# A change to a kernel

A Trainium2 kernel in raw Bass. Each change is traced through the code before it is run; then its result is given, and at the end why.

## The inputs

The reference program's inputs, by name, type and shape:

~~~text
x: float32 [1250, 512]
src: int32 [20000]
dst: int32 [20000]
edge_attr_4: float32 [20000, 4]
edge_attr_8: float32 [20000, 8]
L0_gnn_Wq: float32 [512, 512]
L0_gnn_Wk: float32 [512, 512]
L0_gnn_Wv: float32 [512, 512]
L0_gnn_Wo: float32 [512, 512]
L0_gnn_ln1_g: float32 [512]
L0_gnn_ln1_b: float32 [512]
L0_gnn_ln2_g: float32 [512]
L0_gnn_ln2_b: float32 [512]
L0_gnn_W1: float32 [512, 256]
L0_gnn_b1: float32 [256]
L0_gnn_W2: float32 [256, 512]
L0_gnn_b2: float32 [512]
L0_ffn_gate_w: float32 [8, 512]
L0_ffn_gate_b: float32 [8]
L0_ffn_w1: float32 [8, 512, 2048]
L0_ffn_b1: float32 [8, 2048]
L0_ffn_w2: float32 [8, 2048, 512]
L0_ffn_b2: float32 [8, 512]
L1_gnn_W_up0: float32 [128, 128]
L1_gnn_W_up1: float32 [128, 128]
L1_gnn_W_mlp1: float32 [8, 64]
L1_gnn_W_mlp2: float32 [64, 64]
L1_gnn_W_mlp3: float32 [64, 64]
L1_gnn_W_mlp4: float32 [64, 512]
L1_gnn_W_out0: float32 [256, 128]
L1_gnn_W_out1: float32 [256, 128]
L1_ffn_Wr_sp: float32 [512, 8]
L1_ffn_br_sp: float32 [8]
L1_ffn_Wr_fq: float32 [512, 8]
L1_ffn_br_fq: float32 [8]
L1_ffn_Ws1: float32 [512, 256]
L1_ffn_bs1: float32 [256]
L1_ffn_Ws2: float32 [256, 512]
L1_ffn_bs2: float32 [512]
L1_ffn_W1_sp: float32 [8, 512, 256]
L1_ffn_b1_sp: float32 [8, 256]
L1_ffn_W2_sp: float32 [8, 256, 512]
L1_ffn_b2_sp: float32 [8, 512]
L1_ffn_W1_fq: float32 [8, 512, 256]
L1_ffn_b1_fq: float32 [8, 256]
L1_ffn_W2_fq: float32 [8, 256, 512]
L1_ffn_b2_fq: float32 [8, 512]
~~~

## The kernel

This version passes the check below. Parts that the changes do not touch are left out, as marked.

~~~python
import math
from contextlib import ExitStack
import concourse.bass as bass
from concourse import mybir
F32 = mybir.dt.float32
F16 = mybir.dt.float16
F32R = mybir.dt.float32r
I32 = mybir.dt.int32
U32 = mybir.dt.uint32
ALU = mybir.AluOpType
ACT = mybir.ActivationFunctionType
X_AXIS = mybir.AxisListType.X
NODES, DIM, EDGES = 1250, 512, 20000
P = 125
TILES = NODES // P
KC = DIM // 128
HEADS, DK = 8, 64
LANES, EPP = 128, 1
HALFB, BLOCKS, REGIONS, REGION, CRING = 64, 2 * TILES, 4, 1024, 12
# ... lines 20 to 23 left out
BATCH = 16
# ... lines 25 to 34 left out
CHUNKS = [(0, 512), (512, 512), (1024, NODES - 1024)]
EXPERTS = 8
CAP0 = int(1.2 * NODES / EXPERTS)
ROWS0 = CAP0 + 1
SPLIT = 32
HALF0 = ROWS0 // 2
HALF0_PARTS = ((0, HALF0 // 16 * 16), (HALF0 // 16 * 16, HALF0))
# ... lines 42 to 47 stand in the diff
BANKS = ("sp", "fq")
SILU_2MOM = 1.679177
# ... lines 50 to 52 left out
        self.engine, self.done, self.n = engine, done, 0
# ... lines 54 to 57 left out
def gnn_moe_gnn_moe(nc, I, out):
# ... lines 59 to 63 left out
    def tile_in(stack):
        return lambda name, shape, dt=F32: stack.enter_context(nc.sbuf_tensor(fresh(name), shape, dt))
    def bank_in(stack):
        return lambda name, shape, dt=F32: stack.enter_context(nc.psum_tensor(fresh(name), shape, dt))
    finished = []
    def sems_in(stack):
        def allocate(*names):
            handles = [nc.alloc_semaphore(name=fresh(n)) for n in names]
            stack.callback(finished.extend, handles)
            return handles
        return allocate
# ... lines 75 to 80 left out
    def dram(name, shape, dt=F32):
        return nc.dram_tensor(name, shape, dt, kind="Internal").ap()
    rec_dram = dram("rec_dram", (SLOTS, REC))
# ... lines 84 to 91 stand in the diff
        sb = tile_in(top)
        X = sb("X", [P, TILES, DIM])
        FT = sb("FT", [128, KC, NODES])
        ident = sb("ident", [128, 128])
# ... lines 96 to 102 stand in the diff
        low = sb("low", [128, GROUPS])
        def front(KT, V, turnI, spotI, endI):
            with ExitStack() as st:
# ... lines 106 to 108 left out
                consts, blanked, fill_ready, filled = sems_in(st)("consts_ready", "tails_blank", "fill_ready", "rec_filled")
# ... lines 110 to 112 left out
                stats_done, root_done, applied, turned, turned_moved = sems_in(st)(
                    "ln_stats", "ln_root", "ln_applied", "x_turned", "turned_moved")
                done, moved, upper_moved, v_moved = sems_in(st)(
# ... lines 116 to 127 left out
                base, grp = sb("base", [LANES, BLOCKS]), sb("grp", [LANES, BLOCKS])
# ... lines 129 to 148 left out
                jobs = [(which, j, c0, cn) for which in range(2) for j in range(KC) for c0, cn in CHUNKS]
# ... lines 150 to 155 left out
                with nc.Block() as block:
                    @block.sync
                    def _(sp):
# ... lines 159 to 172 left out
                        sp.dma_start(X[0:120], x_rows[0:120]).then_inc(x_in, 16)
                        sp.dma_start(X[120:P], x_rows[120:P]).then_inc(x_in, 16)
                        for i, name in enumerate(("L0_gnn_Wq", "L0_gnn_Wk", "L0_gnn_Wv")):
# ... lines 176 to 181 stand in the diff
                            sp.wait_ge(moved, (j + 1) * len(CHUNKS))
                            for half in range(2):
# ... lines 184 to 186 left out
                        sp.wait_ge(zeroed, zeros_in)
                    @block.gpsimd
                    def _(pool):
# ... lines 190 to 198 left out
                        nc.gpsimd.memset(tiny[:], EPS)
                        nc.gpsimd.iota(numbers[:], pattern=[[1, GROUPS]], base=0, channel_multiplier=0,
# ... lines 201 to 207 stand in the diff
                        nc.gpsimd.affine_select(out=ident[:], in_=ident[:], compare_op=ALU.not_equal, fill=1.0,
                                                base=0, pattern=[[-1, 128]], channel_multiplier=1)
                        nc.gpsimd.affine_select(out=earlier[:], in_=earlier[:], compare_op=ALU.is_ge, fill=1.0,
                                                base=0, pattern=[[1, 128]], channel_multiplier=-1).then_inc(consts, 1)
                        pool.wait_ge(consts, 2)
# ... lines 213 to 393 left out
                mv = sb("mv", [P, TILES, 2])
# ... lines 395 to 440 left out
        def turning(stack, src, dst, chunks, ready=None):
            chunks = chunks or [lambda t, k=k: src[:, t, 128 * k:128 * (k + 1)] for k in range(KC)]
            ps = bank_in(stack)("ps", [128, 4, 512])
            turned, moved = sems_in(stack)("turned", "moved")
# ... lines 445 to 614 left out
                S = sb("S", [P, 2, NODES])
# ... lines 616 to 677 left out
                        def step(r, par, h, earlier, after):
                            i = 2 * r + par
                            n = HEADS * i + h
                            if after >= 2:
                                pe.wait_ge(masked, n + 2)
                                ahead = (HEADS * par + h + 2) // HEADS
                                scores(ahead % 2, (h + 2) % HEADS, r + 1 + ahead // 2)
                            if earlier >= 2:
                                if h % 2 == 0:
                                    pe.wait_ge(copied, 2 * n)
                                if h == 2:
                                    pe.wait_ge(normed, i + 1)
                                values(par if h >= 2 else 1 - par, (h // 2 - 1) % PAIRS, h % 2)
                                if h == 1:
                                    spread_inverse(1 - par, i)
                            if after >= 1:
                                pe.wait_ge(copied, 2 * (n + 1))
                                pe.wait_ge(probs_ready, n + 2)
                                turn((h + 1) % HEADS)
# ... lines 697 to 739 left out
                        def step(r, par, h, earlier, after):
                            i = 2 * r + par
                            n = HEADS * i + h
                            if after >= 2:
                                dve.wait_ge(turned, 2 * (n + 1))
                                ahead = (HEADS * par + h + 2) // HEADS
                                mask(n + 2, ahead % 2, (h + 2) % HEADS, r + 1 + ahead // 2)
                            if h == 1 and earlier >= 2:
                                normalise(i - 1, 1 - par)
                            if after >= 1:
                                if earlier >= 3:
                                    dve.wait_ge(valued, pairs_before(r, par, h))
                                copy(n + 1, h + 1)
                            if h == 3 and i + 1 < TILES:
                                deepen(i + 1)
                            if h == HEADS - 1:
                                dve.wait_ge(probs_ready, n + 1)
                                nc.vector.reciprocal(rz[:], z[:, par, :]).then_inc(inverse, 1)
                                nc.vector.tensor_scalar(has[:], mx[:, par, h:h + 1], 1e20, None, ALU.is_lt).then_inc(inverse, 1)
                                dve.wait_ge(inverse, 3 * i + 2)
                                nc.vector.tensor_scalar(rz_wide[:], rz[:].unsqueeze(2).to_broadcast([P, HEADS, DK]),
                                                        has[:], None, ALU.mult).then_inc(inverse, 1)
# ... lines 762 to 784 left out
                        def step(r, par, h, earlier, after):
                            n = 2 * HEADS * r + HEADS * par + h
                            if h == 1 and earlier >= 2:
                                lift(2 * r + par - 1, 1 - par)
                            if after >= 2:
                                ahead = (HEADS * par + h + 2) // HEADS
                                exp(n + 2, ahead % 2, (h + 2) % HEADS)
                            if after >= 1:
                                if earlier >= 3:
                                    act.wait_ge(valued, pairs_before(r, par, h))
                                copy(n + 1, h + 1)
# ... lines 796 to 813 left out
                mixed, stats1, root1, steps, normed1 = sems_in(st)("mixed", "stats1", "root1", "steps", "normed1")
# ... lines 815 to 826 left out
                st6, mv = sb("st6", [P, 3, 6]), sb("mv", [P, 3, 2, 2])
# ... lines 828 to 1100 left out
        def edge_layers(stack, inputs, banks):
# ... lines 1102 to 1136 left out
            def on_act(act, step):
# ... lines 1138 to 1141 left out
                if stage == 0:
                    used = REC * cols // 64
                    nc.scalar.activation(fT[0:used, x, :], banks[x][0:used, 0:128], ACT.Copy).then_inc(out[x], 1)
                else:
                    if stage == 3 and batch >= 4:
                        act.wait_ge(stored[batch % 4], 16 * (batch // 4))
                    dst = (h1[:, x, 0:cols], h2[:, x, 0:cols], h3[:, batch % 4, 0:cols])[stage - 1]
                    nc.scalar.activation(dst, banks[x][:, 0:cols], ACT.Silu, scale=scales[stage - 1]).then_inc(out[x], 1)
            def store(sp, batch):
                cols = 64 * min(8, ETILES - 8 * batch)
                sp.wait_ge(out[batch % 2], 4 * (batch // 2) + 4)
                sp.dma_start(h3_dram[:, 512 * batch:512 * batch + cols], h3[:, batch % 4, 0:cols]).then_inc(stored[batch % 4], 16)
            def all_stored(sp):
# ... lines 1155 to 1161 stand in the diff
                    "place_steps", "nodes_numbered", "w8_ready", "turned", "first_out", "second_out", "compared", "ranked")
                upper_in, lower_in, unit_in, rows_in, owned, own_ready, bases_ready, slot_steps, sent = sems_in(st)(
                    "upper_in", "lower_in", "unit_in", "rows_in", "owned", "own_ready", "bases_ready", "slot_steps", "rows_sent")
                idxF = sb("idxF", [P, TILES, 2])
                oh = sb("oh", [P, 2, TILES, EXPERTS])
                w8, tmp, routed = (sb("w8", [P, TILES, EXPERTS]), sb("tmp", [P, TILES, EXPERTS]),
                                   sb("routed", [P, TILES, EXPERTS]))
# ... lines 1169 to 1179 stand in the diff
                ps = pb("ps", [128, 2, 2048])
                wide = [P, TILES, EXPERTS]
                OWN = 1280
                layer_pe, layer_act, store_hidden, all_stored = edge_layers(st, edges, [ps[:, x, 1536:2048] for x in range(2)])
                LAYERS = 8 * -(-ECHUNKS // 2)
                FIRST, SECOND = 8, 24
                with nc.Block() as block:
                    @block.sync
                    def _(sp):
# ... lines 1189 to 1195 stand in the diff
                        column = zeros[:SPLIT + EXPERTS, 0:1]
                        nc.gpsimd.tensor_copy(unit[:], column.to_broadcast([SPLIT + EXPERTS, EXPERTS]))
                        nc.gpsimd.tensor_copy(w8T[:], column.to_broadcast([SPLIT + EXPERTS, NODES])).then_inc(zeroed, 1)
# ... lines 1199 to 1205 stand in the diff
                            step(nc.gpsimd.tensor_tensor(mine, parts[:, t, :, 0], parts[:, t, :, 1], ALU.add))
                            step(nc.gpsimd.tensor_tensor(mine, mine, parts[:, t, :, 2], ALU.add))
                            step(nc.gpsimd.tensor_scalar(kept[:, t, :], mine, CAP0 - 0.5, None, ALU.is_lt))
                            step(nc.gpsimd.tensor_tensor(mine, mine, base[:, t, :], ALU.add))
# ... lines 1210 to 1212 left out
                            for c in range(2):
                                pool.indirect_dma_start(
                                    out=xin0, out_offset=bass.IndirectOffsetOnAxis(ap=slot_in[:, t, c:c + 1], axis=0),
                                    in_=N[:, t, :], in_offset=None).then_inc(sent, 16)
                        pool.wait_ge(sent, 16 * 2 * TILES)
# ... lines 1218 to 1224 stand in the diff
                        for c in range(2):
                            step(nc.vector.tensor_tensor(oh[:, c], e8, idxF[:, :, c:c + 1].to_broadcast(wide), ALU.is_equal))
# ... lines 1227 to 1232 left out
                        dve.sem_inc(w8_ready, 1)
                        dve.wait_ge(zeroed, 1)
                        for first in (0, SPLIT):
                            rows = slice(first, first + EXPERTS)
                            nc.vector.tensor_copy(unit[rows, :], ident[rows, rows]).then_inc(unit_in, 1)
                        dve.wait_ge(numbered, 1)
                        step(nc.vector.tensor_copy(nodeF[:], node[:]))
# ... lines 1240 to 1245 stand in the diff
                                                w8T[0:EXPERTS, :].bitcast(F32).rearrange("e (t n) -> e t n", n=P), ALU.subtract
                                                ).then_inc(lower_in, 1)
                        for c, copied in enumerate((first_out, second_out)):
# ... lines 1249 to 1255 left out
                        dve.sem_inc(own_ready, 1)
                        for n in range(2 * TILES):
# ... lines 1258 to 1261 left out
                            if t > 0:
                                nc.vector.tensor_scalar(junk[:, n % 2, 0:P * t], full[:, 0:P * t], mine, None, ALU.is_ge, ALU.add,
                                                        accum_out=parts[:, t, c, 0:1])
                            nc.vector.tensor_scalar(junk[:, n % 2, P * t:NODES], full[:, P * t:NODES], mine, None,
                                                    ALU.is_gt, ALU.add, accum_out=parts[:, t, c, 1:2])
# ... lines 1267 to 1279 stand in the diff
                            layer_pe(pe, step)
# ... lines 1281 to 1283 left out
                        for c in range(2):
# ... lines 1285 to 1288 left out
                            last.then_inc(turned, 1)
# ... lines 1290 to 1314 left out
                    def _(act):
# ... lines 1316 to 1322 left out
                        act.wait_ge(zeroed, 2)
                        nc.scalar.activation(by_tile(w8T[0:EXPERTS, :]), row_of_tiles(0), ACT.Copy).then_inc(upper_in, 1)
                        nc.scalar.activation(by_tile(ohT[0:EXPERTS, 0, :]), row_of_tiles(1), ACT.Copy).then_inc(first_out, 1)
                        act.wait_ge(turned, 2)
                        nc.scalar.activation(by_tile(ohT[0:EXPERTS, 1, :]), row_of_tiles(1), ACT.Copy).then_inc(second_out, 1)
                        for step in range(FIRST, LAYERS):
                            layer_act(act, step)
        def fill_zeros(sp, target, zeroed):
# ... lines 1331 to 1337 stand in the diff
            def program(pool):
                for t in range(TILES):
                    for c in range(choices):
                        pool.indirect_dma_start(
                            out=target, out_offset=bass.IndirectOffsetOnAxis(ap=slots[:, t, c:c + 1], axis=0),
                            in_=src[:, t, :], in_offset=None).then_inc(sent, 16)
                pool.wait_ge(sent, 16 * TILES * choices)
            return program
        def first_weights(stack):
            sb = tile_in(stack)
            W1, W2 = sb("W1_0", [128, KC, HID0]), sb("W2_0", [128, MC0, DIM])
            w1_loaded, w2_loaded, b_loaded = sems_in(stack)("w1_loaded0", "w2_loaded0", "b_loaded")
            b1raw, b2raw = sb("b1raw", [EXPERTS * MC0, 128]), sb("b2raw", [EXPERTS * KC, 128])
            def load(sp):
# ... lines 1352 to 1356 left out
        def experts0(first):
            with ExitStack() as st:
                sb, pb = tile_in(st), bank_in(st)
# ... lines 1360 to 1376 stand in the diff
                hid = sb("hid", [128, MC0, ROWS0])
                hid_ps, y_ps, turn_ps = pb("hid_ps", [128, 4, 512]), pb("y_ps", [128, 2, 512]), pb("turn_ps", [128, 2, 512])
                with nc.Block() as block:
                    def load_rows(sp, e, b):
                        rows = xin0[bass.ds(e * ROWS0, ROWS0), :].rearrange("(c p) d -> p c d", p=HALF0)
                        for p0, p1 in HALF0_PARTS:
                            sp.dma_start(xe[b][p0:p1], rows[p0:p1]).then_inc(x_loaded[b], 16)
# ... lines 1384 to 1390 left out
                    def _(sp):
# ... lines 1392 to 1395 left out
                        with sp.Fori(0, EXPERTS // 2 - 1) as r:
# ... lines 1397 to 1427 stand in the diff
                        nc.tensor.transpose(y_ps[:, 0, 0:EXPERTS * MC0], b1raw[:], ident[:])
                        nc.tensor.transpose(y_ps[:, 1, 0:EXPERTS * KC], b2raw[:], ident[:EXPERTS * KC, :EXPERTS * KC]
                                            ).then_inc(b_turned, 1)
                        pe.wait_ge(b_ready, 2)
                        pe.sem_inc(back_moved, 2)
                        def turn(r, b):
                            e = 2 * r + b
                            pe.wait_ge(x_loaded[b], 32 * (r + 1))
                            for c in range(2):
                                if not (isinstance(r, int) and e == 0):
                                    pe.wait_ge(back_moved, 2 * (e - 1) + c + 1)
# ... lines 1439 to 1486 left out
                    def _(act):
# ... lines 1488 to 1491 left out
                        def rows_in(e):
                            for c in range(2):
                                act.wait_ge(x_turned, 2 * e + c + 1)
                                nc.scalar.activation(xT[:, :, HALF0 * c:HALF0 * (c + 1)],
                                                     turn_ps[:, c, 0:KC * HALF0].rearrange("p (k n) -> p k n", k=KC),
                                                     ACT.Copy).then_inc(x_moved, 1)
                        def hidden(e):
                            for m in range(MC0):
                                act.wait_ge(hid_done, MC0 * e + m + 1)
                                nc.scalar.activation(hid[:, m, :], hid_ps[:, m % 4, 0:ROWS0], ACT.Gelu,
                                                     bias=b1T[:, bass.ds(e * MC0 + m, 1)]).then_inc(hid_moved, 1)
                        rows_in(0)
                        with act.Fori(0, EXPERTS - 1) as e:
                            hidden(e)
                            rows_in(e + 1)
# ... lines 1507 to 1557 stand in the diff
                def turn(t):
                    pe.wait_ge(normed, t + 1)
                    if t >= 1:
                        pe.wait_ge(moved, t)
# ... lines 1562 to 1564 left out
                    last.then_inc(turned, 1)
                def mix(t):
                    pe.wait_ge(moved, t + 1)
# ... lines 1568 to 1579 left out
            def on_act(act):
# ... lines 1581 to 1608 left out
            def on_dve(dve, between):
                step = Chain(dve, steps)
                def scale(t):
                    dve.wait_ge(root_done, t + 1)
# ... lines 1613 to 1636 stand in the diff
            LOOPS = (len(SIZES) - 1) // 2
            OHY, SUMS, LAG = 4, 4, 2
            with ExitStack() as st:
# ... lines 1640 to 1643 left out
                arrived = sems_in(st)(*[f"rows_arrived{t}" for t in range(BATCH)])
                h3_in = sems_in(st)("hidden_in0", "hidden_in1")
                (w_loaded, w_scaled, cleared, local, weighed, products, summed, taken, idx_ready, numbered, one_hots, weighted,
                 tick) = sems_in(st)(
# ... lines 1648 to 1654 left out
                rows = sb("rows", [128, BATCH, DIM])
                lane = sb("lane", [128, HALFB])
                oh, ohy = sb("oh", [128, 2, BATCH, HALFB]), sb("ohy", [128, OHY, 4, HALFB])
# ... lines 1658 to 1664 stand in the diff
                        for par in range(2):
# ... lines 1666 to 1672 left out
                with nc.Block() as block:
# ... lines 1674 to 1680 stand in the diff
                        for c in range(ECHUNKS):
                            if c == 2:
                                store_rows(sp)
# ... lines 1684 to 1688 left out
                    def _(pool):
# ... lines 1690 to 1696 stand in the diff
                            nc.gpsimd.tensor_copy(idx[:, par, 0:tiles], srcI[:, bass.ds(BATCH * g, tiles)]).then_inc(idx_ready, 1)
                            pool.wait_ge(idx_ready, g + 2)
                            pool.sem_inc(tick, 1)
                            for t in range(tiles):
                                pool.wait_ge(products, BATCH * g + t + 1)
                                pool.sem_inc(tick, 1)
                                pool.indirect_dma_start(
                                    out=rows[:, t, :], out_offset=None, in_=up_dram,
                                    in_offset=bass.IndirectOffsetOnAxis(ap=idx[:, par, t:t + 1], axis=0)
                                ).then_inc(arrived[t], 16)
                        rounds(pool, gather)
                    @block.tensor
                    def _(pe):
# ... lines 1710 to 1718 left out
                        def sum_tile(t):
                            first, last_of = t % EPP == 0, t % EPP == EPP - 1
# ... lines 1721 to 1753 left out
                    def _(act):
                        def work(g, par, tiles):
                            act.wait_ge(one_hots, g + 1)
                            act.sem_inc(tick, 1)
                            for t in range(tiles):
                                act.wait_ge(summed, BATCH * g + t + 1 + BATCH - OHY)
                                act.sem_inc(tick, 1)
                                for i in range(4):
                                    last = nc.scalar.activation(ohy[:, t % OHY, i, :], oh[:, par, t, :], ACT.Copy,
# ... lines 1763 to 1769 stand in the diff
                        rounds(act, work)
                    @block.vector
                    def _(dve):
# ... lines 1773 to 1787 left out
                        def between(t):
                            if t < 2:
                                first = CLEARED_BY_DVE + 2 * t
                                nc.vector.memset(MSG[:, first:first + 2, :], 0.0).then_inc(cleared, 1)
                            elif t == LATE:
                                dve.wait_ge(recs_loaded, 16)
                                nc.vector.tensor_copy(srcI[:], RECS[:, :, 0]).then_inc(idx_ready, 1)
                                nc.vector.memset(local_dst[:, GROUPS:, :], -1.0)
                                nc.vector.tensor_tensor(local_dst[:, 0:GROUPS], RECS[:, :, 1].rearrange("p (g t) -> p g t", t=EPP),
                                                        low[:].unsqueeze(2).to_broadcast([128, GROUPS, EPP]), ALU.subtract
                                                        ).then_inc(local, 1)
                            elif t == LATE + 1:
                                dve.wait_ge(w_loaded, 32)
                                nc.vector.tensor_scalar(W4[:], W4[:], SILU_2MOM / math.sqrt(EHID), None, ALU.mult).then_inc(w_scaled, 1)
                                dve.wait_ge(w_scaled, 1)
                                nc.vector.tensor_scalar(W4[:, 384:512], W4[:, 384:512], 1 / math.sqrt(3), None, ALU.mult
                                                        ).then_inc(w_scaled, 1)
                            elif t == LATE + 2:
                                dve.wait_ge(numbered, 1)
                                dve.wait_ge(local, 1)
                                mark(0, 0, BATCH)
# ... lines 1809 to 1853 left out
                st6, mv = sb("st6", [P, TILES, 6]), sb("mv", [P, TILES, 2])
# ... lines 1855 to 2127 left out
        def bank_weights(stack, bank, up=None):
# ... lines 2129 to 2139 left out
        def tile_biases(stack, expertI):
            RING = 5
# ... lines 2142 to 2159 left out
        def experts1(expertI, first, space, N_rows, slots_of_second, biases, picks, result):
            STORES = 3
# ... lines 2162 to 2177 left out
                added, result_stored = sems_in(st)("added", "result_stored")
# ... lines 2179 to 2221 left out
                    def fetch(pool, bank, t, dst, done):
                        source, slots, _ = picks[bank]
                        pool.indirect_dma_start(out=dst, out_offset=None, in_=source,
                                                in_offset=bass.IndirectOffsetOnAxis(ap=slots(t), axis=0)).then_inc(done, 16)
# ... lines 2226 to 2352 left out
        with ExitStack() as attention:
            sb1 = tile_in(attention)
# ... lines 2355 to 2361 left out
            attend(KT, V, LA, FT, QS, tiles_scored, q_split, stage, split)
# ... lines 2363 to 2382 stand in the diff
                top_of, slots = sb2("top_of", [P, 2 * TILES]), sb2("slots", [128, 2 * TILES], I32)
                expertI = sb2("expertI", [P, 2 * TT1], I32)
                biases, load_first_biases = tile_biases(ffn, expertI)
                N = MSG[:P, 0:TILES, :]
                tail(MSG, N, top_of, slots, expertI, load_first_bank, load_first_biases)
                picks = [(yout1[bank], lambda t, b=b: slots[:, 2 * t + b:2 * t + b + 1], lambda t, b=b: top_of[:, 2 * t + b:2 * t + b + 1])
# ... lines 2389 to 2411 left out
~~~

## The check

Each version is built for the chip and then run in the instruction-level simulator with its race detector on. The run must end, and the outputs must be finite and agree with the reference within bounds. A version can fail by a data race, a semaphore race, a deadlock, NaN or inf, wrong values, a read of memory that it has not written, or a refusal by the build. The simulator fills memory that was never written with NaN and refuses most reads of bytes that still belong to an earlier tile.

## Change 1, to the kernel above

~~~diff
--- before.py
+++ after.py
@@ -42,6 +42,8 @@
 TILE_PARTS = ((0, P // 8 * 8), (P // 8 * 8, P))
 HID0 = 2048
 MC0 = HID0 // 128
+EXTRA = 8
+WIDE_ROW = DIM + EXTRA
 FF1 = 256
 TT1 = (NODES + EXPERTS * (LANES - 1)) // LANES
 ROWS1 = TT1 * LANES
@@ -84,8 +86,8 @@
     h3_dram = dram("h3_dram", (128, 512 * ECHUNKS))
     q_dram = dram("q_dram", (DK, HEADS, NODES))
     up_dram = dram("up_dram", (NODES, DIM))
-    xin0 = dram("xin0", (EXPERTS * ROWS0 + 2 * NODES, DIM))
-    yout0 = dram("yout0", (EXPERTS * ROWS0, DIM))
+    xin0 = dram("xin0", (EXPERTS * ROWS0 + 2 * NODES, WIDE_ROW))
+    x_dense = dram("x_dense", (NODES + 128, DIM))
     xin1 = {b: dram("xin1_" + b, (ROWS1, DIM)) for b in BANKS}
     yout1 = {b: dram("yout1_" + b, (ROWS1, DIM)) for b in BANKS}
     with top:
@@ -96,7 +98,7 @@
         ones = sb("ones", [128, 128])
         before = sb("before", [128, 128])
         earlier = sb("earlier", [128, 128])
-        zeros = sb("zeros", [128, DIM])
+        zeros = sb("zeros", [128, WIDE_ROW])
         count = sb("count", [128, 128])
         tiny = sb("tiny", [128, 1])
         blockI = sb("blockI", [128, GROUPS + 1], I32)
@@ -176,6 +178,7 @@
                             sp.dma_start(W[i][:], I[name].rearrange("(k p) n -> p k n", p=128)).then_inc(w_in[i], 16)
                         sp.wait_ge(consts, 1)
                         zeros_in = fill_zeros(sp, xin0, zeroed)
+                        zeros_in += fill_zeros(sp, x_dense[NODES:NODES + 128, :], zeroed)
                         for bank in BANKS:
                             zeros_in += fill_zeros(sp, xin1[bank], zeroed)
                         for j in range(KC):
@@ -201,7 +204,9 @@
                                        allow_small_or_imprecise_dtypes=True)
                         nc.gpsimd.iota(count[:], pattern=[[1, 128]], base=0, channel_multiplier=0,
                                        allow_small_or_imprecise_dtypes=True)
-                        nc.gpsimd.memset(zeros[:], 0.0).then_inc(consts, 1)
+                        nc.gpsimd.iota(zeros[:, DIM + 4:WIDE_ROW], pattern=[[0, 4]], base=NODES, channel_multiplier=1,
+                                       allow_small_or_imprecise_dtypes=True)
+                        nc.gpsimd.memset(zeros[:, 0:DIM + 4], 0.0).then_inc(consts, 1)
                         pool.wait_ge(consts, 1)
                         nc.gpsimd.affine_select(out=before[:], in_=before[:], compare_op=ALU.is_ge, fill=1.0,
                                                 base=0, pattern=[[-1, 128]], channel_multiplier=1)
@@ -1155,7 +1160,7 @@
                 for b in range(4):
                     sp.wait_ge(stored[b], 16 * len(range(b, ECHUNKS, 4)))
             return on_pe, on_act, store, all_stored
-        def place_choices(N, best, bestI, weight, slot_in, slot_out, sync_work, edges):
+        def place_choices(N, best, bestI, slot_in, sync_work, edges):
             with ExitStack() as st:
                 sb, pb = tile_in(st), bank_in(st)
                 steps, numbered, w8_ready, turned, first_out, second_out, compared, ranked = sems_in(st)(
@@ -1169,11 +1174,10 @@
                 w8T = sb("w8T", [SPLIT + EXPERTS, NODES], F32R)
                 ohT = sb("ohT", [SPLIT + EXPERTS, 2, NODES], F32R)
                 unit = sb("unit", [SPLIT + EXPERTS, EXPERTS], F32R)
-                (zeroed,) = sems_in(st)("zeroed")
+                zeroed, tagged, x_stored = sems_in(st)("zeroed", "rows_tagged", "x_stored")
                 junk, same = sb("junk", [P, 2, NODES]), sb("same", [P, 2, P])
                 own = sb("own", [P, TILES, 2])
                 parts = sb("parts", [P, TILES, 2, 3])
-                rank, keep = sb("rank", [P, TILES, 2]), sb("keep", [P, TILES, 2])
                 base, node, nodeF = (sb("base", [P, TILES, 2]), sb("node", [P, TILES, 2], I32),
                                      sb("nodeF", [P, TILES, 2]))
                 place, kept = sb("place", [P, TILES, 2]), sb("kept", [P, TILES, 2])
@@ -1189,7 +1193,11 @@
                         sync_work(sp)
                         for b in range(ECHUNKS):
                             store_hidden(sp, b)
+                            if b < TILES:
+                                for p0, p1 in TILE_PARTS:
+                                    sp.dma_start(x_dense[P * b + p0:P * b + p1, :], X[p0:p1, b, :]).then_inc(x_stored, 16)
                         all_stored(sp)
+                        sp.wait_ge(x_stored, 32 * TILES)
                     @block.gpsimd
                     def _(pool):
                         step = Chain(pool, slot_steps)
@@ -1199,7 +1207,10 @@
                         nc.gpsimd.tensor_copy(ohT[:], column.unsqueeze(2).to_broadcast([SPLIT + EXPERTS, 2, NODES])).then_inc(zeroed, 1)
                         nc.gpsimd.iota(node[:], pattern=[[P, TILES], [NODES, 2]], base=EXPERTS * ROWS0,
                                        channel_multiplier=1).then_inc(numbered, 1)
+                        nc.gpsimd.iota(N[:, :, DIM + 4:WIDE_ROW], pattern=[[P, TILES], [0, 4]], base=0, channel_multiplier=1,
+                                       allow_small_or_imprecise_dtypes=True).then_inc(tagged, 1)
                         pool.wait_ge(bases_ready, 1)
+                        pool.wait_ge(tagged, 3)
                         for t in range(TILES):
                             pool.wait_ge(ranked, 2 * (t + 1))
                             mine = place[:, t, :]
@@ -1218,7 +1229,6 @@
                     @block.vector
                     def _(dve):
                         step = Chain(dve, steps)
-                        nc.vector.memset(slot_out[:], 0)
                         step(nc.vector.memset(parts[:], 0.0))
                         step(nc.vector.tensor_copy(idxF[:], bestI[:, :, 0:2]))
                         e8 = count[:P, 0:EXPERTS].unsqueeze(1).to_broadcast(wide)
@@ -1240,6 +1250,8 @@
                         step(nc.vector.scalar_tensor_tensor(out=base[:], in0=idxF[:], scalar=float(ROWS0), in1=nodeF[:],
                                                             op0=ALU.mult, op1=ALU.subtract))
                         dve.sem_inc(bases_ready, 1)
+                        nc.vector.tensor_copy(N[:, :, DIM:DIM + 2], best[:, :, 0:2]).then_inc(tagged, 1)
+                        nc.vector.tensor_copy(N[:, :, DIM + 2:DIM + 4], idxF[:]).then_inc(tagged, 1)
                         dve.wait_ge(upper_in, 1)
                         nc.vector.tensor_tensor(w8T[SPLIT:SPLIT + EXPERTS, :].rearrange("e (t n) -> e t n", n=P),
                                                 ps[:EXPERTS, 0, 0:128 * TILES].rearrange("e (t n) -> e t n", n=128)[:, :, 0:P],
@@ -1267,13 +1279,6 @@
                             nc.vector.scalar_tensor_tensor(out=same[:, n % 2, :], in0=full[:, P * t:P * (t + 1)], scalar=mine,
                                                            in1=earlier[:P, :P], op0=ALU.is_equal, op1=ALU.mult,
                                                            accum_out=parts[:, t, c, 2:3]).then_inc(ranked, 1)
-                        dve.wait_ge(ranked, 2 * TILES)
-                        step(nc.vector.tensor_reduce(rank[:], parts[:], X_AXIS, ALU.add))
-                        step(nc.vector.tensor_scalar(keep[:], rank[:], CAP0 - 0.5, None, ALU.is_lt))
-                        step(nc.vector.scalar_tensor_tensor(out=rank[:], in0=idxF[:], scalar=float(ROWS0), in1=rank[:],
-                                                            op0=ALU.mult, op1=ALU.add))
-                        step(nc.vector.tensor_tensor(slot_out[:P], rank[:], keep[:], ALU.mult))
-                        step(nc.vector.tensor_tensor(weight[:], best[:, :, 0:2], keep[:], ALU.mult))
                     @block.tensor
                     def _(pe):
                         for step in range(0, FIRST):
@@ -1331,7 +1336,7 @@
             starts = range(0, target.shape[0], 128)
             for r in starts:
                 m = min(128, target.shape[0] - r)
-                sp.dma_start(target[r:r + m, :], zeros[:m, :]).then_inc(zeroed, 16)
+                sp.dma_start(target[r:r + m, :], zeros[:m, 0:target.shape[1]]).then_inc(zeroed, 16)
             return 16 * len(starts)
         def row_scatter(stack, src, slots, choices, target):
             (sent,) = sems_in(stack)("rows_sent")
@@ -1360,17 +1365,18 @@
                 x_loaded = sems_in(st)("x_loaded0", "x_loaded1")
                 w1_loaded = [first[2], *sems_in(st)("w1_loaded1")]
                 w2_loaded = [first[3], *sems_in(st)("w2_loaded1")]
-                stored = sems_in(st)("stored0", "stored1")
-                (last_stored,) = sems_in(st)("last_stored")
+                landed = sems_in(st)("rows_landed0", "rows_landed1")
                 (b_turned, b_ready, x_turned, x_moved, hid_done, hid_moved, y_done, y_moved, back_done,
-                 back_moved, y_free, tick) = sems_in(st)(
+                 back_moved, matched, noted, tick) = sems_in(st)(
                     "b_turned", "b_ready", "x_turned", "x_moved", "hid_done", "hid_moved", "y_done",
-                    "y_moved", "back_done", "back_moved", "y_free", "tick")
+                    "y_moved", "back_done", "back_moved", "choices_matched", "rows_noted", "tick")
                 W1 = [first[0], sb("W1_1", [128, KC, HID0])]
                 W2 = [first[1], sb("W2_1", [128, MC0, DIM])]
                 b1raw, b2raw, b_loaded = first[4:]
                 b1T, b2T = sb("b1T", [128, EXPERTS * MC0]), sb("b2T", [128, EXPERTS * KC])
-                xe = [sb(f"xe{i}", [HALF0, 2, DIM]) for i in range(2)]
+                xe = [sb(f"xe{i}", [HALF0, 2, WIDE_ROW]) for i in range(2)]
+                match, weight = sb("match", [HALF0, 2, EXPERTS, 2]), sb("weight", [HALF0, EXPERTS, 2])
+                nodeI = sb("nodeI", [HALF0, EXPERTS, 2], I32)
                 ye = [sb(f"ye{i}", [HALF0, 2, DIM]) for i in range(2)]
                 flat = FT[:].rearrange("p k n -> p (k n)")
                 xT, yT = (flat[:, KC * ROWS0 * i:KC * ROWS0 * (i + 1)].rearrange("p (k n) -> p k n", k=KC) for i in range(2))
@@ -1397,31 +1403,26 @@
                             for b in range(2):
                                 sp.wait_ge(hid_done, MC0 * (2 * r + b + 1))
                                 sp.sem_inc(tick, 1)
+                                sp.wait_ge(noted, 2 * (2 * r + b + 1))
+                                sp.sem_inc(tick, 1)
                                 load_rows(sp, 2 * r + 2 + b, b)
                                 load_first(sp, 2 * r + 2 + b, b)
                                 sp.wait_ge(y_done, KC * (2 * r + b + 1))
                                 sp.sem_inc(tick, 1)
                                 load_second(sp, 2 * r + 2 + b, b)
-                        last = EXPERTS - 1
-                        for c in range(2):
-                            sp.wait_ge(back_moved, 2 * last + c + 3)
-                            first = last * ROWS0 + HALF0 * c
-                            for p0, p1 in HALF0_PARTS:
-                                sp.dma_start(yout0[first + p0:first + p1, :], ye[last % 2][p0:p1, c, :]).then_inc(last_stored, 16)
-                        sp.wait_ge(last_stored, 64)
                     @block.gpsimd
                     def _(pool):
-                        def store(r, b):
-                            pool.wait_ge(back_moved, 2 * (2 * r + b + 1) + 2)
-                            pool.sem_inc(tick, 1)
-                            rows = yout0[bass.ds((2 * r + b) * ROWS0, ROWS0), :].rearrange("(c p) d -> p c d", p=HALF0)
-                            pool.dma_start(rows, ye[b][:]).then_inc(stored[b], 16)
-                            pool.wait_ge(stored[b], 16 * (r + 1))
-                            pool.sem_inc(y_free, 1)
-                        with pool.Fori(0, EXPERTS // 2 - 1) as r:
-                            for b in range(2):
-                                store(r, b)
-                        store(EXPERTS // 2 - 1, 0)
+                        for e in range(EXPERTS):
+                            b = e % 2
+                            pool.wait_ge(noted, 2 * (e + 1))
+                            if e >= 1:
+                                pool.wait_ge(landed[1 - b], 32 * ((e - 1) // 2 + 1))
+                            for c in range(2):
+                                pool.wait_ge(back_moved, 2 * e + c + 3)
+                                pool.indirect_dma_start(
+                                    out=x_dense, out_offset=bass.IndirectOffsetOnAxis(ap=nodeI[:, e, c:c + 1], axis=0),
+                                    in_=ye[b][:, c, :], in_offset=None, compute_op=ALU.add).then_inc(landed[b], 16)
+                        pool.wait_ge(landed[(EXPERTS - 1) % 2], 32 * (EXPERTS // 2))
                     @block.tensor
                     def _(pe):
                         pe.wait_ge(b_loaded, 32)
@@ -1507,51 +1508,53 @@
                         hidden(EXPERTS - 1)
                     @block.vector
                     def _(dve):
-                        dve.sem_inc(y_free, 2)
                         dve.wait_ge(b_ready, 2)
-                        with dve.Fori(0, EXPERTS // 2) as r:
-                            for b in range(2):
-                                e = 2 * r + b
-                                for d in range(KC):
-                                    dve.wait_ge(y_done, KC * e + d + 1)
-                                    nc.vector.tensor_scalar(yT[:, d, :], y_ps[:, d % 2, 0:ROWS0], b2T[:, bass.ds(e * KC + d, 1)],
-                                                            None, ALU.add).then_inc(y_moved, 1)
-                                dve.wait_ge(y_free, e + 1)
-                                for c in range(2):
-                                    dve.wait_ge(back_done, 2 * e + c + 1)
-                                    nc.vector.tensor_copy(ye[b][:, c, :], turn_ps[:HALF0, c, :]).then_inc(back_moved, 1)
-        def send_rows(stack, picks, turn_ps, up_ps):
-            RING = 8
+                        for e in range(EXPERTS):
+                            r, b = divmod(e, 2)
+                            dve.wait_ge(x_loaded[b], 32 * (r + 1))
+                            nc.vector.tensor_copy(nodeI[:, e, :], xe[b][:, :, DIM + 4]).then_inc(noted, 1)
+                            for c in range(2):
+                                nc.vector.scalar_tensor_tensor(out=match[:, c, e, :], in0=xe[b][:, :, DIM + 2 + c], scalar=float(e),
+                                                               in1=xe[b][:, :, DIM + c], op0=ALU.is_equal, op1=ALU.mult
+                                                               ).then_inc(matched, 1)
+                            dve.wait_ge(matched, 2 * (e + 1))
+                            nc.vector.tensor_tensor(weight[:, e, :], match[:, 0, e, :], match[:, 1, e, :], ALU.add).then_inc(noted, 1)
+                            for d in range(KC):
+                                dve.wait_ge(y_done, KC * e + d + 1)
+                                nc.vector.tensor_scalar(yT[:, d, :], y_ps[:, d % 2, 0:ROWS0], b2T[:, e * KC + d:e * KC + d + 1],
+                                                        None, ALU.add).then_inc(y_moved, 1)
+                            dve.wait_ge(noted, 2 * (e + 1))
+                            if e >= 2:
+                                dve.wait_ge(landed[b], 32 * r)
+                            for c in range(2):
+                                dve.wait_ge(back_done, 2 * e + c + 1)
+                                nc.vector.tensor_scalar(ye[b][:, c, :], turn_ps[:HALF0, c, :], weight[:, e, c:c + 1], None, ALU.mult
+                                                        ).then_inc(back_moved, 1)
+        def send_rows(stack, turn_ps, up_ps):
             sb = tile_in(stack)
-            arrived = sems_in(stack)(*[f"expert_rows{i}" for i in range(RING)])
-            (wup_in, added, stats_done, root_done, steps, scaled, normed, turned, moved, mixed, rows_out, stored) = sems_in(stack)(
-                "wup_in", "added", "ln_stats", "ln_root", "ln_steps", "ln_scaled", "normed", "turned", "turned_moved",
+            x_back = sems_in(stack)(*[f"x_back{t}" for t in range(TILES)])
+            (wup_in, stats_done, root_done, steps, scaled, normed, turned, moved, mixed, rows_out, stored) = sems_in(stack)(
+                "wup_in", "ln_stats", "ln_root", "ln_steps", "ln_scaled", "normed", "turned", "turned_moved",
                 "mixed", "rows_out", "rows_stored")
             W = sb("Wup", [128, 2, MUL])
-            got = sb("got", [128, RING, DIM])
             st6, mv = sb("st6", [P, TILES, 6]), sb("mv", [P, TILES, 2])
             root, rstd, shift = sb("root", [P, TILES]), sb("rstd", [P, TILES]), sb("shift", [P, TILES])
             N, NT = sb("Nup", [P, 2, DIM]), sb("NTup", [128, 2, 4, P])
             out_rows = sb("out_rows", [P, TILES, DIM])
-            jobs = [(t, *pick) for t in range(TILES) for pick in picks]
-            per_tile = len(picks)
             def load(sp):
+                for t in range(TILES):
+                    if t == 2:
+                        load_mixer(sp)
+                    for p0, p1 in TILE_PARTS:
+                        sp.dma_start(X[p0:p1, t, :], x_dense[P * t + p0:P * t + p1, :]).then_inc(x_back[t], 16)
+            def load_mixer(sp):
                 sp.dma_start(W[:, 0, :], I["L1_gnn_W_up0"]).then_inc(wup_in, 16)
                 sp.dma_start(W[:, 1, :], I["L1_gnn_W_up1"]).then_inc(wup_in, 16)
-            def first_added(sp):
-                sp.wait_ge(added, per_tile)
             def store(sp):
                 for t in range(TILES):
                     sp.wait_ge(rows_out, t + 1)
                     for p0, p1 in TILE_PARTS:
                         sp.dma_start(up_dram[P * t + p0:P * t + p1, :], out_rows[p0:p1, t, :]).then_inc(stored, 16)
-            def fetch(pool):
-                for n, (t, source, slots, _) in enumerate(jobs):
-                    if n >= RING:
-                        pool.wait_ge(added, n - RING + 1)
-                    pool.indirect_dma_start(
-                        out=got[:, n % RING, :], out_offset=None, in_=source,
-                        in_offset=bass.IndirectOffsetOnAxis(ap=slots(t), axis=0)).then_inc(arrived[n % RING], 16)
             def all_stored(engine):
                 engine.wait_ge(stored, 32 * TILES)
             def on_pe(pe):
@@ -1613,24 +1616,18 @@
                     step(nc.vector.reciprocal(rstd[:, t:t + 1], root[:, t:t + 1]))
                     nc.vector.scalar_tensor_tensor(out=shift[:, t:t + 1], in0=mv[:, t, 0:1], scalar=-1.0,
                                                    in1=rstd[:, t:t + 1], op0=ALU.mult, op1=ALU.mult).then_inc(scaled, 1)
-                for n, (t, _, _, weight) in enumerate(jobs):
-                    dve.wait_ge(arrived[n % RING], 16 * (n // RING + 1))
-                    if n >= 1:
-                        dve.wait_ge(added, n)
-                    nc.vector.scalar_tensor_tensor(out=X[:, t, :], in0=got[:P, n % RING, :], scalar=weight(t),
-                                                   in1=X[:, t, :], op0=ALU.mult, op1=ALU.add).then_inc(added, 1)
-                    if n % per_tile == 0 and t >= 1:
+                for t in range(TILES):
+                    dve.wait_ge(x_back[t], 32)
+                    step(nc.vector.bn_stats(st6[:, t, :], X[:, t, :]))
+                    nc.vector.bn_aggr(mv[:, t, :], st6[:, t, :]).then_inc(stats_done, 1)
+                    if t >= 1:
                         scale(t - 1)
-                    if n % per_tile == per_tile - 1:
-                        dve.wait_ge(added, n + 1)
-                        step(nc.vector.bn_stats(st6[:, t, :], X[:, t, :]))
-                        nc.vector.bn_aggr(mv[:, t, :], st6[:, t, :]).then_inc(stats_done, 1)
-                        between(t)
+                    between(t)
                 scale(TILES - 1)
             def all_out(engine):
                 engine.wait_ge(rows_out, TILES)
-            return load, first_added, store, fetch, all_stored, on_pe, on_act, on_dve, all_out
-        def messages(MSG, picks):
+            return load, store, all_stored, on_pe, on_act, on_dve, all_out
+        def messages(MSG):
             BATCH = 8
             FULL, REST = ETILES // BATCH, ETILES % BATCH
             SIZES = [BATCH] * FULL + [REST] * (REST > 0)
@@ -1658,7 +1655,7 @@
                 prod = sb("prod", [128, SUMS, 8, MUL])
                 blocks_of = sb("blocks_of", [128, GROUPS + LAG], I32)
                 acc, w_ps = pb("acc", [128, SUMS, 512]), pb("w_ps", [128, 4, 512])
-                load_mix, first_added, store_rows, fetch_rows, rows_stored, mix_on_pe, mix_on_act, mix_on_dve, mixed_out = send_rows(st, picks, w_ps[:, 2, :], (w_ps[:, 1, :], w_ps[:, 3, :]))
+                load_mix, store_rows, rows_stored, mix_on_pe, mix_on_act, mix_on_dve, mixed_out = send_rows(st, w_ps[:, 2, :], (w_ps[:, 1, :], w_ps[:, 3, :]))
                 CLEARED_BY_DVE, LATE = 4, 4
                 def rounds(engine, body):
                     with engine.Fori(0, LOOPS) as r:
@@ -1674,7 +1671,6 @@
                     @block.sync
                     def _(sp):
                         load_mix(sp)
-                        first_added(sp)
                         sp.dma_start(RECS[:], rec_dram.rearrange("(p c) w -> p c w", p=128)).then_inc(recs_loaded, 16)
                         for half in range(2):
                             sp.dma_start(W4[EHID * half:EHID * (half + 1), :], I["L1_gnn_W_mlp4"]).then_inc(w_loaded, 16)
@@ -1690,7 +1686,6 @@
                         nc.gpsimd.iota(lane[:], pattern=[[1, HALFB]], base=0, channel_multiplier=0,
                                        allow_small_or_imprecise_dtypes=True).then_inc(numbered, 1)
                         pool.sem_inc(products, BATCH)
-                        fetch_rows(pool)
                         pool.wait_ge(idx_ready, 1)
                         rows_stored(pool)
                         def gather(g, par, tiles):
@@ -1763,7 +1758,7 @@
                                                                 scale=RECS[:, bass.ds(BATCH * g + t, 1), 4 + i])
                                 last.then_inc(weighted, 1)
                         rest = [128, BLOCKS - CLEARED_BY_DVE - 4, DIM]
-                        nc.scalar.activation(MSG[:, CLEARED_BY_DVE + 4:, :], zeros[:].unsqueeze(1).to_broadcast(rest), ACT.Copy
+                        nc.scalar.activation(MSG[:, CLEARED_BY_DVE + 4:, :], zeros[:, 0:DIM].unsqueeze(1).to_broadcast(rest), ACT.Copy
                                              ).then_inc(cleared, 1)
                         mix_on_act(act)
                         act.wait_ge(recs_loaded, 16)
@@ -2363,20 +2358,19 @@
         with ExitStack() as moe:
             sb1 = tile_in(moe)
             best, bestI = sb1("best", [P, TILES, 8]), sb1("bestI", [P, TILES, 8], U32)
-            weight = sb1("weight", [P, TILES, 2])
-            slot_in, slot_out = sb1("slot_in", [P, TILES, 2], I32), sb1("slot_out", [128, TILES, 2], I32)
+            slot_in = sb1("slot_in", [P, TILES, 2], I32)
             with ExitStack() as first:
                 weights_of_first, load_first_weights = first_weights(first)
                 with ExitStack() as routing:
                     sb2 = tile_in(routing)
-                    N, probs = sb2("N", [P, TILES, DIM]), sb2("probs", [P, TILES, EXPERTS])
+                    N, probs = sb2("N", [P, TILES, WIDE_ROW]), sb2("probs", [P, TILES, EXPERTS])
                     edges, load_edges, clear_edges = edge_inputs(routing)
-                    dense(N, probs, best, bestI, load_edges, clear_edges)
-                    place_choices(N, best, bestI, weight, slot_in, slot_out, load_first_weights, edges)
+                    dense(N[:, :, 0:DIM], probs, best, bestI, load_edges, clear_edges)
+                    place_choices(N, best, bestI, slot_in, load_first_weights, edges)
                 experts0(weights_of_first)
             recycle()
             MSG = sb1("MSG", [128, BLOCKS, DIM])
-            messages(MSG, [(yout0, lambda t, c=c: slot_out[:, t, c:c + 1], lambda t, c=c: weight[:, t, c:c + 1]) for c in range(2)])
+            messages(MSG)
             with ExitStack() as ffn:
                 sb2 = tile_in(ffn)
                 first_bank, load_first_bank = bank_weights(ffn, BANKS[0])
~~~

### Trace

1. The diff, hunk by hunk.
 - Constants: `EXTRA = 8`, `WIDE_ROW` = 520.
 - DRAM: `xin0` is (4004, 520), `yout0` goes, and `x_dense` is (1378, 512).
 - `zeros` is [128, 520]. `fill_zeros` also blanks rows 1250 to 1377 of `x_dense`. A Pool iota writes columns 516 to 519 of `zeros`; the memset covers 0 to 515.
 - `place_choices`: semaphores `tagged`, `x_stored`; stores of X to `x_dense`; tags in N columns 512 to 519; `rank`, `keep`, `slot_out`, `weight` removed.
 - `fill_zeros` slices its source.
 - `experts0`: `landed`, `matched`, `noted`; tiles `match`, `weight`, `nodeI`; wider `xe`; accumulating scatters replace the stores.
 - `send_rows`: the gather ring is replaced by `x_back` loads of X.
 - `messages` and the caller: signatures, `zeros[:, 0:DIM]`, wider N.

2. Blank rows. The `zeros` tail iota gives 1250 + partition, so blank row r carries node 1250 + (r mod 128). Is that tail complete when SP passes `sp.wait_ge(consts, 1)`? The increment is on the memset issued after the iota. The Trainium skill's page "GPSIMD Engine Reference" says that each core begins the next instruction only after its own share of the previous one, and that an instruction completes when all eight cores do. A finished memset therefore implies a finished iota.
 `zeros[:m, 0:target.shape[1]]` is 520 wide for `xin0` and 512 wide for `x_dense` and `xin1`, so no tag reaches the 512-wide targets. The last `xin0` piece is 4004 - 31*128 = 36 rows. `zeros_in` includes the extra 16, and `sp.wait_ge(zeroed, zeros_in)` collects it.

3. Tags in N. The iota value is 125t + p, constant over 4 columns. `x_dense[P * b + p0:...]` stores X row p of tile b at 125b + p, the same numbering. Columns 512 and 513 are the two weights; 514 and 515 are the expert numbers in float.
 Can the scatter read them early? There are three increments of `tagged`, one Pool and two DVE, and `pool.wait_ge(tagged, 3)` needs all three. `idxF` was written several `step` calls earlier and already feeds the base computation. The source row `N[:, t, :]` and the `xin0` row are both 520 elements. Column 519 is covered by `DIM + 4:WIDE_ROW`, so no byte of the row is unwritten.

4. Stores of X. `if b < TILES` inside `range(ECHUNKS)`: 20000 edges need at least 157 tiles of 128, so at least 20 chunks, and b = 0 to 9 all occur. Each b starts two DMAs (partitions 0 to 119 and 120 to 124); 20 * 16 = 320 = `32 * TILES`, waited before the block ends. No printed line of this block writes X. The blank fills touch rows 1250 and above only.

5. Removed DVE tail. `dve.wait_ge(ranked, 2 * TILES)` goes with its readers. Pool still waits `2 * (t + 1)`, up to 20, so every `parts` value remains guarded. `slot_out` has no remaining printed reader; the later `messages(MSG)` takes no picks.

6. Expert input. ROWS0 = 188, HALF0 = 94. `xe[b]` is [94, 2, 520] and matches the rearranged rows. The DVE waits `x_loaded[b]` at 32(r+1): e=0 32, e=3 64, e=7 128, with two DMAs per load. `nodeI[:, e, :]` is [94, 2] from column 516 with stride 520, and the values are small integers, exact in float.
 Match: for choice c, (number == e) * weight, and the two choices are added after `dve.wait_ge(matched, 2 * (e + 1))`. A blank row at e = 0 has number 0 equal to 0, times weight 0, giving 0. A dropped choice sits at row 1504 or above and is never loaded, which agrees with the old `keep` factor.

7. Reuse of `xe`. SP waits `noted` at 2(2r+b+1): r=0,b=0 2; r=1,b=0 6; r=2,b=1 12. The weight add gives the second increment of each expert, after the matches finish. The next expert's nodeI copy cannot supply it early, because `dve.wait_ge(noted, 2 * (e + 1))` stands before the next pass. PE's reads remain behind `hid_done`. Could SP and DVE wait on each other? The DVE makes its notes for e before any `y_done` wait of e; by their own waits they need only the load of e, issued after e-2, and in the DVE's queue they also stand behind its waits for e-1. No cycle forms.

8. Output side. `back_moved` starts at 2 from PE. After half c of expert e it is 2 + 2e + c + 1 = 2e + c + 3, Pool's wait: e=0 3, 4; e=4 11, 12; e=7 17, 18. Can the early 2 stand in for a DVE increment? The first copy needs `back_done`, which PE reaches only after its own `sem_inc`.
 `ye[b]` reuse: e=2 waits landed[0] at 32, e=5 waits landed[1] at 64, e=7 waits landed[1] at 96, each equal to all earlier scatters of that bank. Pool's final wait is landed[1] at 128, and its e=7 pass has waited landed[0] at 128.

9. Accumulation. The page "DMA: Bandwidth & Descriptors" warns that repeated indices in one accumulating scatter, and accumulates in flight together on the same bytes, lose additions. Within one DMA of 94 rows, real nodes are distinct because a node's two choices are different experts, and blanks are distinct because 94 consecutive r differ mod 128. Between experts, `landed[1 - b]` separates them: e=1 waits landed[0] 32, e=4 landed[1] 64.
 The two halves of one expert are not separated. Do they share an address? Real nodes do not. Blanks do only for ranks a and a + 128, both blank with a at most 59, so for an expert with at most 59 rows. There are 2500 choices over 8 experts, an average of 312 against capacity 187; a full expert leaves only rank 187 blank, but the average does not show that each expert is full. Such a collision would add zero to a row nobody reads, though a detector could name it. This remains a small data-dependent risk. A detector taking the whole of `x_dense` as the footprint would object always, yet the kernel already lets 20 scatters into `xin0` run unseparated. That is evidence, not proof, because these also read their destination.

10. Legality. The accumulate is issued from GpSimd, as that page requires. The final `tensor_scalar` reads one PSUM tensor plus an SBUF pointer scalar. `scalar_tensor_tensor` has both inputs in the same `xe`, starting at partition 0.

11. Return of X. Each `x_back[t]` has its own two DMAs and is waited at 32. `x_dense` is complete at the end of the previous block. bn_stats of t now precedes `scale(t - 1)`, whose `root_done` t depends on `stats_done` t, issued a pass before. The SP queue has no wait in `load`, so RECS is issued and LATE = 4 can pass. ACT's reads of X follow `scaled`, hence `x_back`.

12. Space in `experts0`, bytes: X 20480, FT 20000, weights 131072, hid 12032, xe 8320, ye 8192, raw and turned biases 1664, new small tiles 256, constants about 4640, blocks about 1400, best/bestI/slot_in 720. That is about 208800 of about 212,800, which fits. The growth in this scope is under 300 bytes. In `place_choices` N's 320 are offset by 320 removed, leaving the 32 of `zeros`; `got` frees 16 KiB later.

13. Weighing. No certain fault was found. Left-out lines of `dense` and PE's `turn` take N and `xe` by slices not printed. The riskiest new access is the pair of accumulating scatters of one expert; distinct nodes per expert and `pool.wait_ge(landed[1 - b], ...)` close it apart from nearly empty experts. The forecast is a pass, with a data race as the main alternative.

Verdict before the run: it passes the check (chance of passing: 77 in 100).

### Result

The version failed with a data race.

~~~text
RaceCondition: Single-core race (core 0)
READ(x_dense) without proper synchronization with prior op WRITE(x_dense) that updates rows_landed0 to 16, but this READ only waited on rows_landed0 >= 0. Both are SDMA packets (numbered per (queue, engine) ring, over the whole run, in the order their producers registered them): prior is packet #177 on SWDGE queue 0 (qPoolDynamic) engine 4; current is packet #178 on SWDGE queue 0 (qPoolDynamic) engine 7: different SDMA engines of one queue, and nothing but a waited semaphore orders packets across engines. Remedy: wait the earlier DMA's semaphore before issuing the later one, or keep every pack [cut]
Prior Instruction I-9613 :  PL DMACopy out=[dt.float32@x_dense_set:[[512, 1378], [1, 512]]] in=[dt.float32@ye0_set:[[1024, 94], [1, 512]], dt.int32@nodeI_set:[[16, 94], [1, 1]], R[Pool_last_index_9611]] queue=qPoolDynamic mode=Copy oob_is_err=True cce_op=AluOpType.add single_packet=False ant_dge_precooked=False  update:S[rows_landed0]+=16
Current Instruction I-9617 :  PL DMACopy out=[dt.float32@x_dense_set:[[512, 1378], [1, 512]]] in=[dt.float32@ye0_set+512:[[1024, 94], [1, 512]], dt.int32@nodeI_set+1:[[16, 94], [1, 1]], R[Pool_last_index_9615]] queue=qPoolDynamic mode=Copy oob_is_err=True cce_op=AluOpType.add single_packet=False ant_dge_precooked=False  update:S[rows_landed0]+=16
~~~

## Trying a fix

Step 9 names it: for expert 0, I-9617 (`nodeI_set+1`, c = 1) reads all 1378 rows of `x_dense` while I-9613 (c = 0) may still write, on engines 7 and 4. `rows_landed0` needs 16 before the second half; the wait belongs between the scatters. The message is cut.

~~~diff
--- before.py
+++ after.py
@@ -1420,4 +1420,6 @@
                             for c in range(2):
                                 pool.wait_ge(back_moved, 2 * e + c + 3)
+                                if c == 1:
+                                    pool.wait_ge(landed[b], 32 * (e // 2) + 16)
                                 pool.indirect_dma_start(
                                     out=x_dense, out_offset=bass.IndirectOffsetOnAxis(ap=nodeI[:, e, c:c + 1], axis=0),
~~~

The new wait asks 16 at e = 0 and 1, 48 at e = 2 and 112 at e = 7: all earlier scatters of that bank and the first half of this one. The second half is issued only afterwards, so it cannot fill the count. The first half needs nothing from the second, so no cycle forms. Experts stay separated by `landed[1 - b]`. The later loads of X have not run yet and remain the main risk; a pass is likely. Chance of passing: 82 in 100.

The patched version passed the check.

The pass confirms that the missing order lay between the halves. The patch cures it with a real completion wait; the patched version was not run on a chip. It gives up the overlap of one expert's two scatters, and keeps the rest of the change. The printed code shows no other unordered pair of these scatters. The cause's "reads all 1378 rows" holds only for the printed footprint: `nodeI` selects 94 rows for each scatter.

## Why change 1 failed

An accumulate reads its destination and writes it later, so a second one on the same bytes needs the first one's completion, whatever queue both use; the page "DMA: Bandwidth & Descriptors" gives this rule. Before the change Pool made one plain store into `yout0` for each of experts 0 to 6 and waited `stored[b]` straight after it; SP stored expert 7 with plain DMAs.

By the code the halves of an expert share no real row, and shared blank rows would add zero to rows that the printed loads never read. On a chip no output should suffer (not run), so by the code the added wait supplies the order that the detector asks for and changes no output value.

The trace in hindsight. Step 9 reached the very pair: "The two halves of one expert are not separated." It then set it aside by arguing about addresses, and by "the kernel already lets 20 scatters into `xin0` run unseparated. That is evidence, not proof". Those are plain writes; the new ones also read their destination, as the same sentence admits. What a checker takes as the footprint of a runtime-indexed destination was left open and then weighed as small. Its "small data-dependent risk" was the likely fault and was weighed too small: both halves of expert 0 can name the same blank row, and the whole `x_dense` in the message is the printed operand, not the rows that `nodeI` selects.

The printed code showed `out=x_dense` whole, indices known only in `nodeI`, and no `landed` wait between c = 0 and c = 1.

Step 13 says that distinct nodes and `pool.wait_ge(landed[1 - b], ...)` close the pair "apart from nearly empty experts": that wait stands outside the c loop and orders only experts, so nothing orders the halves where they share blank rows. The counts of steps 8 and 9 hold, and so does the address argument for real rows, but they supply no wait between the halves.

To carry over. When accumulating indirect DMAs go into one tensor, look for a completion wait between any two that may touch the same bytes or whose indices are known only at run time, including those of an inner loop. Runtime indices that meet only on blank rows, where zero is added, may leave the values right without satisfying the race detector.
